# A change to a kernel

A Trainium2 kernel in Tile. Each change is traced through the code before it is run; then its result is given, and at the end why.

## The reference

~~~python
import numpy as np
import jax
import jax.numpy as jnp
def _softmax(x, axis=-1):
    return jax.nn.softmax(x, axis=axis)
def _gelu(x):
    return jax.nn.gelu(x, approximate=True)
def _silu(x):
    return jax.nn.silu(x)
def _sigmoid(x):
    return jax.nn.sigmoid(x)
def _layernorm(x, axis=-1, eps=1e-5):
    m = jnp.mean(x, axis=axis, keepdims=True)
    v = jnp.var(x, axis=axis, keepdims=True)
    return (x - m) / jnp.sqrt(v + eps)
def _scatter_add(tgt, idx, src, axis=0):
    return tgt.at[idx].add(src)
def _segment_sum(src, seg, n):
    return jax.ops.segment_sum(src, seg, n)
kernel_name = 'mk_adj_preln_d1_adj_64_b566e2'
def setup_inputs(seed: int = 0):
    np.random.seed(seed)
    _w = jnp.asarray
    def _rec_inputs():
        import jax
        import jax.numpy as jnp
        _gk = jax.random.key(seed)
        x = -9.806e-05 + 1 * jax.random.normal(jax.random.fold_in(_gk, 1), (4096, 64), jnp.float32)
        _w = (1.0 + jnp.arange(4096, dtype=jnp.float32)) ** -0.5
        _w = _w / _w.mean()
        _pij = jnp.clip(0.00390625 * _w[:, None] * _w[None, :], 0.0, 1.0)
        _a = jax.random.uniform(jax.random.fold_in(_gk, 2), (4096, 4096)) < _pij
        _af = _a.astype(jnp.float32)
        adj = _af
        return x, adj
    x, adj = _rec_inputs()
    def _L0_gnn_setup():
        import jax, jax.numpy as jnp
        import numpy as np
        N, D_IN, D_OUT = (8192, 64, 64)
        MAX_NEIGH = 100
        DECAY = 0.5
        key = jax.random.key(seed)
        k1, k2, k3, k4 = jax.random.split(key, 4)
        stdv = 1.0 / np.sqrt(D_OUT)
        inputs = {'input': jax.random.normal(k1, (N, D_IN), dtype=jnp.float32), 'adj': jax.random.randint(k2, (N, N), 0, 2).astype(jnp.float32), 'weight': jax.random.uniform(k3, (D_IN, D_OUT), minval=-stdv, maxval=stdv, dtype=jnp.float32), 'bias': jax.random.uniform(k4, (D_OUT,), minval=-stdv, maxval=stdv, dtype=jnp.float32)}
        return inputs
    _L0_gnn_all = _L0_gnn_setup()
    _L0_gnn_in = {k: v for k, v in _L0_gnn_all.items() if k in ('weight', 'bias', )}
    del _L0_gnn_all
    return {
        "x": x,
        "adj": adj,
        "L0_gnn_weight": _L0_gnn_in["weight"],
        "L0_gnn_bias": _L0_gnn_in["bias"],
    }
def reference(x, adj, L0_gnn_weight, L0_gnn_bias):
    import jax
    import jax.numpy as jnp
    def _L0_gnn_ref(input, adj, weight, bias):
        import jax, jax.numpy as jnp
        import numpy as np
        N, D_IN, D_OUT = (8192, 64, 64)
        MAX_NEIGH = 100
        DECAY = 0.5
        support = input @ weight
        mask = (adj != 0).astype(support.dtype)
        rank = jnp.cumsum(mask, axis=1)
        deg = rank[:, -1:]
        k = jnp.minimum(deg, float(MAX_NEIGH))
        pos = rank - (deg - k)
        w = mask * jnp.where(pos > 0, DECAY ** (k - pos), 0.0)
        out = w @ support + bias
        return out
    h = jnp.maximum(_layernorm(x, axis=-1), 0.0)
    x = x + _L0_gnn_ref(h, adj, L0_gnn_weight, L0_gnn_bias)
    return x
~~~

## The kernel

This version passes the check below.

~~~python
from contextlib import ExitStack
import concourse.bass as bass
import concourse.tile as tile
from concourse import mybir
from concourse.masks import make_identity
from concourse._compat import with_exitstack
F32 = mybir.dt.float32
F32R = mybir.dt.float32r
BF16 = mybir.dt.bfloat16
F16 = mybir.dt.float16
I8 = mybir.dt.int8
I32 = mybir.dt.int32
U32 = mybir.dt.uint32
U8 = mybir.dt.uint8
AF = mybir.ActivationFunctionType
ALU = mybir.AluOpType
AX = mybir.AxisListType
PE_E, DVE_E, ACT_E, POOL_E = (nc_engine for nc_engine in (
    mybir.EngineType.PE, mybir.EngineType.DVE, mybir.EngineType.Activation, mybir.EngineType.Pool))
MAX_NEIGH = 100
EPS = 1e-5
OFF = 104
SUB = 32
UNIT = 2.0 ** -9
LN2 = 0.6931471805599453
UNITS = [("rows", ((t, 0, 4), (t + 1, 0, 4))) for t in range(0, 30, 2)] + [("columns", ((30, 0, 4), (31, 0, 2), (31, 2, 4)))]
SPANS = {"rows": 8, "columns": 2}
STEP = {0: 2}
U = len(UNITS)
PIECES = [(u, i) for u, (_, pieces) in enumerate(UNITS) for i in range(len(pieces))]
LOADS = []
for u, i in PIECES:
    t, g0, g1 = UNITS[u][1][i]
    step = STEP.get(t, g1 - g0)
    LOADS += [(u, i, k, k + step) for k in range(g0, g1, step)]
DRAINS = [(g, 0, 4, True) for g in range(7)] + [(7, 0, 2, True), (7, 2, 3, True), (7, 3, 4, False)]
STORES = [(0, 0, 16), (1, 0, 12), (1, 12, 14), (1, 14, 15), (1, 15, 16)]
NA, NM, NT, NW, NV, NB = 4, 4, 4, 2, 5, 2
DUE = {
    "fetch": [-686, -126],
    "load": [724, 583, 273, 792, 448, 655, 939, 650, 1013, 730, -119, 964, 1305, 584, 218, 814, 1129, 955, 149, 993, 40,
    765, 956, 78, 684, 958, 306, 922, 424, 450, 164, 71, 1115, 730],
    "load_rest": [-204],
    "turn": [359, 315, 260, 710, 487, 222, 133, -266],
    "turned": [-185, -335, 64, -727, -1045, -251, -968, -881],
    "center": [360, -58, 207, -35],
    "square": [-87, -1268, -175, 619],
    "relu": [-239, 514, 1391, -334],
    "spread": [-680, -580, -580, 15],
    "support": [21, 24, 95, 42],
    "scale": [861, -308, -468, -124],
    "root": [844],
    "power": [174],
    "constants": [-220, -1059],
    "order_of": [1056],
    "count": [1111],
    "counted": [10],
    "first": [-514, -397, -30, -113],
    "second": [-417, 143, 783, 704],
    "convert": [482, 1025, 204, 226, 727, 309, 981, 1114, 367, 687, 1132, 1067, 867, 1749, 1371, 1701, 256, 1583, 1540,
    856, 1257, 1456, 1412, 1612, 1915, 1541, 2485, 1819, 1871, 2184, 1807, 1638, 1616, 2086],
    "flip": [-114, 308, 291, 923, 674, -114, 690, 807, -100, 831, 543, 437, 630, 1887, 1255, 1800, 979, 1228, 961, 744,
    1153, 1971, 1323, 1552, 1990, 1126, 1724, 1289, 2088, 1984, 2223, 1296, 1905, 2123],
    "totals": [-3, 552, -46, 841, 433, 189, 81, 601, 415, -464, -591, 136, 611, 1280, 503, 1008, 578, 335, 987, 424,
    685, 602, 1305, -158, 1197, 1439, 1190, 839, 1469, 919, 1061, 1251, 1091],
    "split": [761, 727, 1045, 717, 751, 769, -156, 772, 17, 1132, 865, 862, 499, 667, 955, 987, 1510, 1187, 1234, 350,
    1194, 1337, 750, 878, 1289, 1830, 1061, 1369, 1498, 1532, 1176, 1109, 1727],
    "suffix": [183, 405, -150, 111, 631, -317, 930, 770, 128, 167, 1286, 587, 1533, 512, 1005, 852, 704, 676, 956, 1751,
    1680, 1362, 1491, 577, 1388, 1268, 1495, 1814, 1765, 1130, 1431, 1709, 2042],
    "clamp": [321, 347, 443, 415, 222, 598, 567, 424, 121, 506, 857, 749, 466, 653, 638, 701, 1299, 997, 674, -57, 972,
    1295, 1419, 477, 1910, 863, 1576, 1079, 584, 801, 1235, 1277, 1913],
    "place": [-25, 778, 16, 550, 117, -32, 40, -6, 92, 41, -143, 48, 468, -231, -158, 1140, 356, 68, 498, 801, 768,
    1322, 971, 1992, 893, 1057, 834, 1829, 1233, 1823, 1881, 1472, 1293],
    "weigh": [-539, -10, 974, 122, -11, -72, 83, 150, 27, 775, 317, 129, -832, -333, -51, 636, 535, 294, 532, 123, 180,
    378, 466, -70, 639, 222, 730, 838, 795, 370, 3, 64, 752, 536, 729, 774, 139, 88, 559, 654, 785, 582, 88, 787, 1053,
    118, 807, 706, 489, 825, 591, 69, 761, 655, 427, 704, 340, 743, -9, 457, 789, 281, 1115, 479, 792, 1172, 665, 313,
    1129, 1711, 790, 1140, 1070, 953, 1054, 509, 1453, 384, 1493, 842, 315, 782, 467, 940, 983, 1433, 1265, 954, 1411,
    876, 1666, 1502, 1255, 848, 803, 1220, 1400, 1237, 1021, 1867, 1311, 858, 1342, 1376, 1740, 1425, 1760, 1471, 2210,
    1505, 1441, 1561, 1791, 1838, 1656, 2274, 2036, 1458, 1383, 852, 799, 1464, 848, 1978, 1179, 1428, 1547, 1352, 796,
    2201, 1653, 1588],
    "aggregate": [405, 292, 97, 611, -155, 1241, -31, 842, 332, 334, 1114, 914, 1063, 882, 706, 826, 632, 748, 1116,
    423, 423, 679, 89, 819, 525, 722, 392, 807, 611, 1238, 1392, -269, 1280, 824, 135, 740, 1044, 980, 682, 959, 368,
    650, 826, 977, 447, 432, 945, 564, 860, 911, 943, 1550, 795, 1481, 1191, 503, 690, 693, 824, 516, 1094, 676, 1580,
    2035, 1092, 1330, 876, 1281, 1390, 1259, 1542, 2317, 1637, 1016, 1566, 1168, 1392, 1083, 962, 1526, 1048, 1123,
    1190, 1017, 661, 1207, 2606, 1891, 1494, 1205, 1663, 1458, 782, 2062, 1503, 2022, 1500, 2071, 2003, 1841, 1219,
    1977, 1613, 827, 1835, 2025, 1748, 1355, 1745, 1953, 2096, 2431, 899, 2009, 1570, 1701, 1819, 1985, 2681, 1641,
    1109, 2260, 2265, 2409, 2272, 1848, 924, 1875],
    "drain": [64, 247, 512, 1185, 1142, 1625, 1534, 1794, 1955, 2201],
    "turn_back": [1333, 1555, 2261, 2462, 2286, 2762, 2419, 1952, 2550, 2777],
    "finish": [403, 912, 821, 1212, 1760, 2467, 1688, 2395, 2803, 2383],
    "store": [10242, 11508, 11343, 11289, 10767],
}
WAIT = 250, 60, 150, 60, 0
PE, DVE, ACT, POOL, SP = range(5)
def width(u, i):
    _, g0, g1 = UNITS[u][1][i]
    return 64 * (g1 - g0)
def offset(u, i):
    return sum(width(u, k) // 2 for k in range(i))
def tasks():
    found = {}
    def task(f, args, engine, due, hold, lag, needs, pool=None):
        if f in DUE:
            due = DUE[f][sum(k[0] == f for k in found)] / 10
        found[f, *args] = f, args, engine, due, hold, lag, needs, pool
    at, when = 6.0, {}
    for u, i in PIECES:
        at += width(u, i) * 5 / 256
        when[u, i] = at
    for r in range(2):
        task("fetch", (r,), SP, 0.5, 0, 0, [])
    def tile_of(n):
        u, i = LOADS[n][:2]
        return UNITS[u][1][i][0]
    for n in range(len(LOADS)):
        task("load", (n,), SP, n, 0, 0, [("convert", m) for m in range(n) if tile_of(m) == tile_of(n) - NA])
    task("load_rest", (), SP, 4, 0, 0, [("load", 2)])
    for h in range(2):
        for t0 in range(0, 16, 4):
            task("turn", (h, t0), PE, 0, 430, 680, [("fetch", h)], ("v", ("turned", h, t0)))
            task("turned", (h, t0), ACT, 0, 480, 640, [("turn", h, t0)])
    for n in range(4):
        task("center", (n,), PE, 1, 860, 1060, [("turned", 1, 12)], ("v", ("relu", n)))
        task("square", (n,), ACT, 1, 480, 640, [("center", n)])
        task("relu", (n,), ACT, 2, 480, 640, [("square", n)])
    for n in range(4):
        task("spread", (n,), PE, 2, 850, 1050, [("square", n)])
    for n in range(4):
        task("support", (n,), PE, 15, 890, 1090, [("relu", n), ("power",)], ("v", ("scale", n)))
        task("scale", (n,), DVE, 10, 610, 730, [("support", n), ("power",)])
    task("root", (), DVE, 3, 480, 600, [("spread", 3)])
    task("power", (), POOL, 3, 2600, 2700, [("root",)])
    task("constants", (0,), DVE, 0, 600, 650, [])
    task("constants", (1,), DVE, 6, 1700, 1750, [])
    task("order_of", (), DVE, 1, 1200, 1250, [("constants", 0)])
    task("count", (), PE, 14, 180, 360, [("order_of",)], ("v", ("counted",)))
    task("counted", (), DVE, 14, 160, 250, [("count",)])
    for i in (0, 2, 1, 3):
        task("first", (i,), ACT, 15, 520, 650, [("scale", i % 2 * 2 + 1), ("support", 3)])
        task("second", (i,), DVE, 15, 610, 740, [("first", i)])
    for n, (u, i, k0, k1) in enumerate(LOADS):
        k = k1 - k0
        due = when[u, i]
        hold = 622 * k + 20
        task("convert", (n,), DVE, due, hold, hold + 170, [("load", n)], ("b", ("flip", n)))
        hold = 268 * k + (60 if UNITS[u][0] == "rows" else 120)
        o = PIECES.index((u, i))
        task("flip", (n,), DVE, due + 2, hold, hold + 120, [("convert", n)] + ([("place", *PIECES[o - NT])] if o >= NT else []))
    for u, i in PIECES:
        kind, pieces = UNITS[u]
        due, w = when[u, i] + 3, width(u, i)
        task("totals", (u, i), PE, due, 470 * w // 512 + 95, 470 * w // 512 + 315, [("flip", n) for n, part in enumerate(LOADS) if part[:2] == (u, i)], ("t", ("split", u, i)))
        task("split", (u, i), ACT, due + 0.5, 2 * w * 833 // 1000 + 50, 2 * w * 833 // 1000 + 190, [("totals", u, i)])
        hold = (650 if kind == "rows" else 350) * w // 256
        task("suffix", (u, i), PE, due + 1, hold, hold + 220, [("split", u, i)], ("t", ("clamp", u, i)))
        task("clamp", (u, i), DVE, due + 1.5, w * 1042 // 1000 + 125, w * 1042 // 1000 + 245, [("suffix", u, i), ("counted",)])
        hold = 750 if w == 256 else 650
        task("place", (u, i), PE, due + 2, hold, hold + 220, [("clamp", u, i), ("constants", 1)], ("v", *[("weigh", u, i, j) for j in range(4)]))
        for j in range(4):
            hold = 4 * w * 833 // 1000 + 52
            needs = [("place", u, i)] + ([("second", j) for j in range(4)] if u == 1 else [])
            task("weigh", (u, i, j), ACT, due + 3 + j, hold, hold + 140, needs, ("w", ("aggregate", u, 7)) if i == j == 0 else None)
    for u, (kind, pieces) in enumerate(UNITS):
        last = len(pieces) - 1
        for k in range(8):
            needs = [("weigh", u, last, 3), ("second", k % 4)] if kind == "rows" else [("weigh", u, last, k // 2), ("second", k // 2)]
            t = pieces[0][0]
            if k == 0 and t % 4 == 0 and t:
                needs += [("drain", d) for d in range(len(DRAINS)) if DRAINS[d][0] == t // 4 - 1]
            task("aggregate", (u, k), PE, when[u, last] + 8 + k, 480, 720, needs)
    for d, (g, i0, i1, on_act) in enumerate(DRAINS):
        u = max(u for u in range(U) if any(g * 4 + i0 <= t < g * 4 + i1 for t, _, _ in UNITS[u][1]))
        due = when[u, len(UNITS[u][1]) - 1] + 15
        k = i1 - i0
        task("drain", (d,), ACT if on_act else DVE, due, 107 * k + 130 if on_act else 134 * k + 125, 107 * k + 270 if on_act else 134 * k + 250, [("aggregate", u, 7)])
        task("turn_back", (d,), PE, due + 1, 109 * k, 109 * k + 230, [("drain", d)], ("t", ("finish", d)))
        task("finish", (d,), DVE, due + 1.5, 2 * (67 * k + 130), 2 * (67 * k + 130) + 60, [("turn_back", d)])
    for s, (r, t0, t1) in enumerate(STORES):
        ends = [d for d, (g, i0, i1, _) in enumerate(DRAINS) if r * 16 + t0 < g * 4 + i1 and g * 4 + i0 < r * 16 + t1]
        task("store", (s,), SP, 1000 + s, 0, 2000, [("finish", d) for d in ends] + [("load", len(LOADS) - 1)])
    return found
SIZES = {"v": NV, "t": NB, "b": NM, "w": NW}
FREE = 1200, 3400, 4000, 5500, 800
FULL = {"place"}
def dma_ns(f, args):
    if f == "fetch":
        return 1250
    u, _, k0, k1 = LOADS[args[0]]
    return (k1 - k0) * (1288 if UNITS[u][0] == "columns" else 1224 if k1 - k0 == 4 else 1247)
def plan():
    todo, kinds = tasks(), {}
    for key, (f, args, engine, *_) in todo.items():
        kinds.setdefault((engine, f), []).append(key)
    ready, free = {None: 0}, list(FREE)
    landed, taken, order = 0, {p: [] for p in SIZES}, []
    while kinds:
        heads = []
        for kind, keys in kinds.items():
            f, args, engine, due, hold, lag, needs, pool = todo[keys[0]]
            if pool:
                needs = needs + (taken[pool[0]] + list(pool[1:]))[:-SIZES[pool[0]]][-len(pool) + 1:]
            if all(r in ready for r in needs):
                heads.append((max([free[engine]] + [ready[r] for r in needs]), due, engine, kind))
        soon, _, engine, _ = min(heads)
        _, at, kind = min((due, at, kind) for at, due, e, kind in heads if e == engine and at <= soon + WAIT[engine])
        key = kinds[kind].pop(0)
        if not kinds[kind]:
            del kinds[kind]
        f, args, _, _, hold, lag, _, pool = todo[key]
        if pool:
            taken[pool[0]] += pool[1:]
        if f in ("load", "fetch"):
            lag = max(landed - at, 2450) + dma_ns(f, args)
            landed = at + lag
        if f in FULL:
            hold, lag = hold + 95, lag + 95
        ready[key] = at + lag + 60
        free[engine] = at + hold
        order.append((at, len(order), hold, engine == PE, f, args))
    return [o[:1] + o[2:] for o in sorted(order, key=lambda o: o[:2])]
@with_exitstack
def kernel_body(
    ctx: ExitStack,
    tc: tile.TileContext,
    x: bass.AP,
    adj: bass.AP,
    weight: bass.AP,
    bias: bass.AP,
    out: bass.AP,
):
    nc = tc.nc
    P = 128
    N, D = x.shape
    B = N // P
    E = 4
    H = 2
    HB = B // H
    RT = N // P
    HT = RT // H
    TG = 4
    W = TG * P
    const = ctx.enter_context(tc.tile_pool(name="const", bufs=1))
    setup = ctx.enter_context(tc.tile_pool(name="setup", bufs=1))
    apool = ctx.enter_context(tc.tile_pool(name="apool", bufs=NA))
    bpool = ctx.enter_context(tc.tile_pool(name="bpool", bufs=NM))
    mpool = ctx.enter_context(tc.tile_pool(name="mpool", bufs=NT))
    wpool = ctx.enter_context(tc.tile_pool(name="wpool", bufs=NW))
    dpool = ctx.enter_context(tc.tile_pool(name="dpool", bufs=1))
    bhpool = ctx.enter_context(tc.tile_pool(name="bhpool", bufs=2))
    opool = ctx.enter_context(tc.tile_pool(name="opool", bufs=1))
    ps_t = ctx.enter_context(tc.tile_pool(name="ps_t", bufs=NB, space=bass.MemoryType.PSUM))
    ps_v = ctx.enter_context(tc.tile_pool(name="ps_v", bufs=NV, space=bass.MemoryType.PSUM))
    ps_a = ctx.enter_context(tc.tile_pool(name="ps_a", bufs=1, space=bass.MemoryType.PSUM))
    adj_v = adj.rearrange("(r p t) n -> p r t n", r=H, t=HT)
    out_v = out.rearrange("(r p t) d -> p r t d", r=H, t=HT)
    xr_v = x.rearrange("(r p t) d -> p r t d", r=H, t=HT)
    quarters = adj.rearrange("(r g p t) (q n) -> r t q p g n", r=H, g=E, t=HT, q=E)
    early = wpool.tile([P, 16 * W], F32R, name="wk").bitcast(F32)
    xt = early[:, 2 * B * D:3 * B * D]
    xs = early[:, :B * D].rearrange("p (b d) -> p b d", d=D)
    rx = early[:, B * D:2 * B * D].rearrange("p (b i) -> p b i", i=P)
    tiles = {}
    xr = const.tile([P, H, HT, D], F32, name="xr")
    def load(n):
        u, i, k0, k1 = LOADS[n]
        kind, pieces = UNITS[u]
        t = pieces[i][0]
        if t not in tiles:
            tiles[t] = apool.tile([P, N], F32, tag="a_sb", name="a_sb")
        if kind == "rows":
            nc.sync.dma_start(tiles[t][:, k0 * N // 4:k1 * N // 4], adj_v[:, t // HT, t % HT, k0 * N // 4:k1 * N // 4])
        else:
            to = tiles[t].rearrange("(q p) (g n) -> q p g n", q=E, g=E)
            for q in range(E):
                nc.sync.dma_start(to[q, :, k0:k1, :], quarters[t // HT, t % HT, q, :, k0:k1, :])
    def fetch(r):
        nc.sync.dma_start(xr[:, r, :, :], xr_v[:, r, :, :])
    w2 = setup.tile([P, H, D], F32, name="w2")
    bias_sb = const.tile([P, 1], F32, name="bias_sb")
    def load_rest():
        nc.sync.dma_start(bias_sb[:D], bias.rearrange("(d o) -> d o", o=1))
    junk = setup.tile([P, 2 * P], BF16, name="junk")
    nc.vector.memset(junk, 0.0)
    nc.vector.memset(w2, 0.0)
    nc.vector.memset(bias_sb, 0.0)
    for h in range(H):
        nc.scalar.dma_start(w2[h * D:(h + 1) * D, h, :], weight)
    pi = setup.tile([P, 6], I32, name="pi")
    nc.gpsimd.iota(pi[:, 0:1], pattern=[[0, 1]], base=0, channel_multiplier=1)
    bits = setup.tile([P, 5], I32, name="bits")
    for i, b in enumerate((4, 96, 3, 31, 24)):
        nc.gpsimd.memset(bits[:, i:i + 1], b)
    thr = setup.tile([P, 4, SUB], F32, name="thr")
    quarter = setup.tile([P, 4, SUB], F32, name="quarter")
    near = const.tile([P, P], F16, name="near")
    rest, far = ({k: const.tile([P, P], F16, name=f"{n}_{k}") for k in ("rows", "columns")} for n in ("rest", "far"))
    past = const.tile([P, P], F16, name="past")
    excess = const.tile([P, 1], F32, name="excess")
    for to, step in ((thr, 1), (quarter, 0)):
        nc.gpsimd.memset(to, 4096.0)
        nc.gpsimd.iota(to[:, :, 4:20], pattern=[[32, 4], [step, 16]], base=0, channel_multiplier=0,
                       allow_small_or_imprecise_dtypes=True)
    idx = setup.tile([P, 2, 4, SUB], F32, name="idx")
    nc.gpsimd.iota(idx, pattern=[[8, 2], [1, 4], [0, SUB]], base=4, channel_multiplier=0, allow_small_or_imprecise_dtypes=True)
    base = 257 * OFF + 1088 * (OFF - SUB + 1)
    fours = setup.tile([P, 2, 4], F32, name="fours")
    nc.gpsimd.iota(fours[:, 0, :], pattern=[[1, 4]], base=20, channel_multiplier=0, allow_small_or_imprecise_dtypes=True)
    for i, c in enumerate((1088 * UNIT, 2.0 ** 23 * UNIT, base * UNIT // 1, base * UNIT % 1)):
        nc.gpsimd.memset(fours[:, 1, i:i + 1], c)
    lane = setup.tile([P, 4, SUB], F32, name="lane")
    nc.gpsimd.iota(lane, pattern=[[0, 4], [1, SUB]], base=0, channel_multiplier=0, allow_small_or_imprecise_dtypes=True)
    ident = const.tile([P, P], F32, name="ident")
    make_identity(nc, ident)
    less = setup.tile([P, H, D], F32, name="less")
    nc.vector.memset(less, 0.0)
    ones = setup.tile([P, H], F32, name="ones")
    nc.vector.memset(ones, 0.0)
    for h in range(H):
        nc.vector.memset(ones[h * D:(h + 1) * D, h:h + 1], 1.0)
    for h in range(H):
        q = slice(h * D, (h + 1) * D)
        nc.vector.tensor_scalar(less[q, h, :], ident[q, q], -1.0 / D, None, op0=ALU.add)
    tri = const.tile([P, P], F16, name="tri")
    nc.gpsimd.memset(tri, 1.0)
    nc.gpsimd.affine_select(out=tri, in_=tri, compare_op=ALU.is_gt, fill=0.0, base=0,
                            pattern=[[-1, P]], channel_multiplier=1)
    nc.gpsimd.affine_select(out=tri.rearrange("p (b l) -> p b l", l=SUB), in_=tri.rearrange("p (b l) -> p b l", l=SUB),
                            compare_op=ALU.is_ge, fill=0.0, base=SUB - 1, pattern=[[SUB, 4], [0, SUB]], channel_multiplier=-1)
    nc.gpsimd.affine_select(out=tri, in_=tri, compare_op=ALU.not_equal, fill=-float(OFF), base=0,
                            pattern=[[-1, P]], channel_multiplier=1)
    band = const.tile([P, 2 * SUB - 4], F16, name="band")
    nc.gpsimd.memset(band, 0.0)
    for q in range(4):
        nc.gpsimd.memset(band[q * SUB:(q + 1) * SUB, SUB - 4 + q:SUB - 3 + q], 257.0)
    over = setup.tile([P, 1], F16, name="over")
    nc.gpsimd.memset(over, -136.0)
    pf = setup.tile([P, 6], F32, name="pf")
    row = pf[:, 4:5]
    where = const.tile([P, 2, P], F16, name="where")
    one = setup.tile([P, 1], F32, name="one")
    used = setup.tile([P, 1], F32, name="used")
    def order_of():
        sub = setup.tile([P, 4], F32, name="sub")
        nc.vector.tensor_scalar(sub[:, 2:3], pf[:, 3:4], 32.0, 1.0, op0=ALU.mult, op1=ALU.add)
        nc.vector.tensor_scalar(sub[:, 3:4], sub[:, 2:3], 1.0, None, op0=ALU.add)
        nc.vector.scalar_tensor_tensor(sub[:, 0:1], pf[:, 1:2], 2.0, sub[:, 2:3], op0=ALU.mult, op1=ALU.add)
        nc.vector.scalar_tensor_tensor(sub[:, 0:1], pf[:, 2:3], 2.0 ** -5, sub[:, 0:1], op0=ALU.mult, op1=ALU.add)
        nc.vector.tensor_scalar(sub[:, 1:2], sub[:, 0:1], 4.0, None, op0=ALU.add)
        nc.vector.tensor_scalar(sub, sub, used, -1.0, op0=ALU.mult, op1=ALU.add)
        at, at4 = (t.rearrange("p j r -> p (j r)") for t in (thr, quarter))
        nc.vector.tensor_scalar(past, at4, sub[:, 2:3], None, op0=ALU.is_lt)
        nc.vector.tensor_scalar(rest["columns"], at, sub[:, 1:2], None, op0=ALU.is_lt)
        nc.vector.tensor_scalar(far["columns"], at4, sub[:, 3:4], None, op0=ALU.is_lt)
        nc.vector.scalar_tensor_tensor(near, at, sub[:, 0:1], rest["columns"], op0=ALU.is_lt, op1=ALU.subtract)
        for to in (rest, far):
            nc.vector.tensor_sub(to["rows"], to["columns"], past)
    def constants(n):
        if n == 0:
            nc.vector.tensor_tensor(pi[:, 1:], pi[:, 0:1].to_broadcast([P, 5]), bits, op=ALU.bitwise_and)
            nc.vector.tensor_copy(pf, pi)
            nc.vector.tensor_scalar(used, pf[:, 5:6], 8.0, None, op0=ALU.is_equal)
            nc.vector.tensor_scalar(one, row, 20.0, -1.0, op0=ALU.is_ge, op1=ALU.mult)
        elif n == 1:
            col = setup.tile([P, 5], F32, name="col")
            nc.vector.scalar_tensor_tensor(col[:, :4], fours[:, 0, :], row, fours[:, 1, :], op0=ALU.is_equal, op1=ALU.mult)
            nc.vector.reduce_sum(col[:, 4:5], col[:, 1:4], axis=AX.X)
            fixed = setup.tile([P, 4, SUB], F32, name="fixed")
            nc.vector.tensor_scalar(fixed, lane, col[:, 0:1], col[:, 4:5], op0=ALU.mult, op1=ALU.add)
            row4 = setup.tile([P, 1], F32, name="row4")
            nc.vector.tensor_scalar(row4, row, -4.0, None, op0=ALU.add)
            pick = setup.tile([P, 2, P], F32, name="pick")
            idx_v = idx.rearrange("p a j l -> p a (j l)")
            nc.vector.tensor_scalar(pick, idx_v, row, 2.0 ** -8, op0=ALU.is_equal, op1=ALU.mult)
            nc.vector.scalar_tensor_tensor(pick, idx_v, row4, pick, op0=ALU.is_equal, op1=ALU.add)
            nc.vector.scalar_tensor_tensor(where, pick, 256 * UNIT,
                                           fixed.rearrange("p j l -> p (j l)").unsqueeze(1).to_broadcast([P, 2, P]),
                                           op0=ALU.mult, op1=ALU.add)
    hr = const.tile([P, B, 2, D], F32R, name="hr")
    sq = xs.rearrange("p (b s) d -> p b (s d)", s=2)
    none = ps_a.tile([P, W], F32, tag="acc", name="none")
    def warm(n):
        for i in range(n):
            nc.tensor.matmul(none[:, :2 * P], junk[:, :P], junk, start=True, stop=True)
    pxs, ns = {}, {}
    def turn(h, t0):
        pv = pxs[h, t0] = ps_v.tile([P, P, 4], F32, tag="v", name="px")
        for t in range(4):
            nc.tensor.transpose(pv[:D, :, t], xr[:, h, t0 + t, :], ident)
    def turned(h, t0):
        to = xt.rearrange("d (p t) -> d p t", t=HT)[h * D:(h + 1) * D, :, t0:t0 + 4]
        nc.scalar.activation(to, pxs.pop((h, t0))[:D], AF.Copy)
    def center(n):
        pxs[n] = ps_v.tile([P, W], F32, tag="v", name="pc")
        nc.tensor.matmul(pxs[n], less.rearrange("p h d -> p (h d)"), xt[:, n * W:(n + 1) * W], start=True, stop=True)
    def square(n):
        nc.scalar.activation(sq[:, 4 * n:4 * n + 4, :], pxs[n].rearrange("p (b l) -> p b l", b=4), AF.Square, scale=D ** -0.5)
    def relu(n):
        nc.scalar.activation(rx[:, 4 * n:4 * n + 4, :], pxs.pop(n).rearrange("p (b l) -> p b l", b=4), AF.Relu)
    def spread(n):
        if n == 0:
            pxs["var"] = ps_a.tile([P, W], F32, tag="acc", name="pd")
        for b in range(4 * n, 4 * n + 4):
            nc.tensor.matmul(pxs["var"][:, H * b:H * (b + 1)], sq[:, b, :], ones, start=True, stop=True)
    def root():
        var, ns["y"], ns["t"] = (setup.tile([P, HB, H], F32, name=n) for n in ("var", "y", "t"))
        nc.vector.tensor_scalar(var, pxs.pop("var")[:, :HB * H].rearrange("p (b h) -> p b h", h=H), EPS, 2.0 ** -76, op0=ALU.add, op1=ALU.mult)
        nc.vector.tensor_scalar(ns["y"].bitcast(I32), var.bitcast(I32), 1, None, op0=ALU.logical_shift_right)
        nc.vector.tensor_scalar(ns["y"].bitcast(I32), ns["y"].bitcast(I32), -1.0, 1597463007.0, op0=ALU.mult, op1=ALU.add)
        ns["v"] = var
    def power():
        y, t, v = ns["y"], ns["t"], ns["v"]
        nc.gpsimd.tensor_scalar(v, v, -0.5, None, op0=ALU.mult)
        for i in range(3):
            nc.gpsimd.tensor_tensor(t, y, y, op=ALU.mult)
            nc.gpsimd.tensor_tensor(t, t, v, op=ALU.mult)
            nc.gpsimd.tensor_scalar(t, t, 1.5, None, op0=ALU.add)
            nc.gpsimd.tensor_tensor(y, y, t, op=ALU.mult)
    def support(n):
        pp = pxs["s", n] = ps_v.tile([P, 4, H, D], F32, tag="v", name="pp")
        for b in range(4):
            nc.tensor.matmul(pp[:, b, :, :], rx[:, 4 * n + b, :], w2.rearrange("p h d -> p (h d)"), start=True, stop=True)
    def scale(n):
        nc.vector.tensor_mul(xs.rearrange("p (h b) d -> p b h d", h=H)[:, 4 * n:4 * n + 4, :, :], pxs.pop(("s", n)),
                             ns["y"][:, 4 * n:4 * n + 4, :].unsqueeze(3).to_broadcast([P, 4, H, D]))
    def piece(i):
        return slice(i * HB // 2, (i + 1) * HB // 2)
    def first(i):
        nc.scalar.activation(hr[:, piece(i), 0, :], xs[:, piece(i), :], AF.Copy)
    def second(i):
        nc.vector.tensor_sub(hr[:, piece(i), 1, :], xs[:, piece(i), :], hr[:, piece(i), 0, :].bitcast(F32))
    def count():
        pxs["count"] = ps_v.tile([P, W], F32, tag="v", name="pn")
        nc.tensor.matmul(pxs["count"][:, :1], near, over, start=True, stop=True)
    def counted():
        nc.vector.tensor_scalar(excess, pxs.pop("count")[:, :1], one, None, op0=ALU.add)
    masks, words, wts, accs, pts, sums8, behind, vs = {}, {}, {}, {}, {}, {}, {}, {}
    def convert(n):
        u, i, k0, k1 = LOADS[n]
        t, k = UNITS[u][1][i][0], 2 * (k1 - k0)
        words[n] = bpool.tile([P, HT // 2 * P, E], U8, name="m8")
        m_v = words[n][:, :k * P, :].rearrange("p (k q) e -> p k e q", q=P)
        a_v = tiles[t][:, k0 * N // 4:k1 * N // 4].rearrange("p (k e q) -> p k e q", e=E, q=P)
        nc.vector.tensor_scalar(m_v, a_v, 0.0, 64.0, op0=ALU.not_equal, op1=ALU.add)
    def flip(n):
        u, i, k0, k1 = LOADS[n]
        kind, pieces = UNITS[u]
        k = 2 * (k1 - k0)
        if (u, i) not in masks:
            masks[u, i] = mpool.tile([P, 4, W // 2, 2], F16, name="mt")
        to = masks[u, i].rearrange("p c i e -> p c (i e)").bitcast(F32)[:, :, :width(u, i)]
        m_v = words.pop(n).rearrange("p q e -> p (q e)").bitcast(F32)[:, :k * P].rearrange("p (k c l) -> p k c l", c=4, l=SUB)
        if kind == "rows":
            nc.vector.transpose(to.rearrange("p c (h r) -> p h c r", r=SUB)[:, 2 * k0:2 * k1], m_v)
        else:
            to = to.rearrange("p c (h g r) -> p h g c r", h=2, r=SUB)
            g0 = pieces[i][1]
            for h in range(2):
                nc.vector.transpose(to[:, h, k0 - g0:k1 - g0], m_v[:, h::2])
    def totals(u, i):
        w = width(u, i)
        tot = pts[u, i, "n"] = ps_t.tile([P, W], F32, tag="t", name="tot")
        for a in range(2):
            for c in range(4):
                nc.tensor.matmul(tot[SUB * c:SUB * (c + 1), :w], band[:, SUB - 12 - 4 * a:2 * SUB - 12 - 4 * a],
                                 masks[u, i][:, c, :w, a], start=(a == 0), stop=(a == 1), skip_group_check=True)
    def split(u, i):
        w = width(u, i)
        sums8[u, i] = dpool.tile([P, 2, W // 2], F16, name="sums8")
        nc.scalar.activation(sums8[u, i][:, :, :w], pts.pop((u, i, "n"))[:, :w].bitcast(U8).rearrange("p (i f) -> p f i", f=4)[:, :2, :],
                             AF.Copy, bias=-136.0)
    def suffix(u, i):
        kind, w = UNITS[u][0], width(u, i)
        px = pts[u, i, "s"] = ps_t.tile([P, W], F32, tag="t", name="ps")
        one8, all8 = (sums8[u, i][:, f, :w] for f in range(2))
        todo = [(px[:, :w], near, one8), (px[:, :w], rest[kind], all8)]
        n = w // SPANS[kind]
        todo += [(px[:, :w - d * n], far[kind], all8[:, d * n:]) for d in range(1, SPANS[kind])]
        if kind == "columns":
            todo += [(px[:, n:w], past, all8[:, :n])]
        for k, (o, l, m) in enumerate(todo):
            nc.tensor.matmul(o, l, m, start=(k == 0), stop=(k == len(todo) - 1), skip_group_check=True)
    def clamp(u, i):
        w = width(u, i)
        behind[u, i] = bhpool.tile([P, W // 2], F16, name="behind")
        nc.vector.tensor_scalar(behind[u, i][:, :w], pts.pop((u, i, "s"))[:, :w], excess, float(MAX_NEIGH), op0=ALU.subtract, op1=ALU.min)
    def place(u, i):
        w = width(u, i)
        for j in range(4):
            vs[u, i, j] = ps_v.tile([P, W], F32, tag="v", name="v")
        for a in range(2):
            for j in range(4):
                q = slice(SUB * j, SUB * (j + 1))
                nc.tensor.matmul(vs[u, i, j][:, a * w:(a + 1) * w], where[q, a, :], behind[u, i][q, :w],
                                 start=(a == 0), stop=False, skip_group_check=True)
        for c in range(4):
            for j in range(4):
                q = slice(SUB * j, SUB * (j + 1))
                nc.tensor.matmul(vs[u, i, j][SUB * c:SUB * (c + 1), :2 * w], tri[q, q],
                                 masks[u, i][q, c, :w, :].rearrange("p i a -> p a i"), start=False, stop=True, skip_group_check=True)
    def weigh(u, i, j):
        kind, pieces = UNITS[u]
        if u not in wts:
            wts[u] = wpool.tile([P, 16 * W], F32R, name="wk")
        w = width(u, i)
        v = vs.pop((u, i, j))[:, :2 * w].bitcast(U8).rearrange("p (x r f) -> p f x r", f=4, x=2 * SPANS[kind])[:, :2]
        if kind == "rows":
            to = wts[u].rearrange("p (s x i j r) -> p i j s x r", s=2, x=16, i=2, j=4)[:, i, j]
        else:
            at = offset(u, i)
            to = wts[u].rearrange("p (j s x n) -> p j s x n", j=4, s=2, x=4)[:, j, :, :, at:at + w // 2]
        nc.scalar.activation(to, v, AF.Exp, scale=-LN2, bias=-38.0 * LN2)
    def aggregate(u, k):
        kind, pieces = UNITS[u]
        t = pieces[0][0]
        g, at = t // TG, t % TG * P
        if g not in accs:
            accs[g] = ps_a.tile([P, W], F32, tag="acc", name="acc")
        if kind == "rows":
            wk = wts[u].rearrange("p (s a h n) -> p s a h n", s=2, a=2, h=8)
            a = k // 4
            todo = [(h * 4 + 2 * a + s, wk[:, s, a, h, :]) for h in (k % 4 * 2, k % 4 * 2 + 1) for s in range(2)]
        else:
            wk = wts[u].rearrange("p (j s a h n) -> p j s a h n", j=4, s=2, a=2, h=2)
            j, a = k // 2, k % 2
            todo = [(j * 8 + h * 4 + 2 * a + s, wk[:, j, s, a, h, :]) for h in range(2) for s in range(2)]
        for m, (b, w) in enumerate(todo):
            nc.tensor.matmul(accs[g][:, at:at + 2 * P], hr[:, b, :, :].rearrange("p s d -> p (s d)"), w, start=(k == m == 0),
                             stop=(k == 7 and m == 3), skip_group_check=True)
    sums = {}
    def drain(d):
        g, i0, i1, on_act = DRAINS[d]
        w = (i1 - i0) * P
        sums[d] = opool.tile([P, W], F32, name="acc_sb") if on_act else opool.tile([P, P], F32, name="acc_part")
        if on_act:
            nc.scalar.activation(sums[d][:, :w], accs[g][:, i0 * P:i1 * P], AF.Identity, bias=bias_sb)
        else:
            nc.vector.tensor_scalar(sums[d][:, :w], accs[g][:, i0 * P:i1 * P], bias_sb, None, op0=ALU.add)
    def turn_back(d):
        g, i0, i1, _ = DRAINS[d]
        pts["o", d] = ps_t.tile([P, TG, 2, D], F32, tag="t", name="po")
        for k in range(i1 - i0):
            nc.tensor.transpose(pts["o", d][:, k, :, :].rearrange("p s d -> p (s d)"), sums[d][:, k * P:(k + 1) * P], ident)
    def finish(d):
        g, i0, i1, _ = DRAINS[d]
        t = slice((g * TG + i0) % HT, (g * TG + i0) % HT + i1 - i0)
        o = xr[:, g * TG // HT, t, :]
        po = pts.pop(("o", d))
        nc.vector.tensor_add(o, po[:, :i1 - i0, 0, :], o)
        nc.vector.tensor_add(o, po[:, :i1 - i0, 1, :], o)
    def store(s):
        r, t0, t1 = STORES[s]
        nc.sync.dma_start(out_v[:, r, t0:t1, :], xr[:, r, t0:t1, :])
    does = {f.__name__: f for f in (
        load, fetch, load_rest, constants, order_of, count, counted, turn, turned, center, square, relu, spread, root, power,
        support, scale, first, second, convert, flip, totals, split, suffix, clamp, place, weigh, aggregate,
        drain, turn_back, finish, store)}
    end = 1200
    for at, hold, on_pe, f, args in plan():
        if on_pe:
            if end is not None and at - end > 700:
                warm(int(at - end) // 215)
            end = None if f == "spread" or end is None else at + hold
        does[f](*args)
    last = {}
    for i in nc.cur_bb.bb.instructions:
        if i.engine in (PE_E, DVE_E, ACT_E, POOL_E):
            if i.engine in last:
                tc.add_manual_dep(i, last[i.engine], mybir.DependencyInfo(
                    mybir.DependencyClass.NoSync, mybir.DependencyReason.DATA), reason="program order")
            last[i.engine] = i.name
_INS = ['x', 'adj', 'L0_gnn_weight', 'L0_gnn_bias']
_OUTS = [((4096, 64), 'float32')]
def kernel(**inputs):
    import numpy as _np
    import concourse.bacc as _bacc
    import concourse.tile as _tile
    from concourse import mybir as _mybir
    from concourse.bass_utils import run_bass_kernel_spmd as _run
    nc = _bacc.Bacc("TRN2", target_bir_lowering=False, num_devices=1)
    arrays, args = {}, []
    for name in _INS:
        a = _np.ascontiguousarray(inputs[name])
        arrays[f"in_{name}_dram"] = a
        args.append(nc.dram_tensor(f"in_{name}_dram", a.shape, _mybir.dt.from_np(a.dtype), kind="ExternalInput").ap())
    for i, (shape, dtype) in enumerate(_OUTS):
        dt = _mybir.dt.from_np(_np.dtype(dtype))
        args.append(nc.dram_tensor(f"out_{i}_dram", shape, dt, kind="ExternalOutput").ap())
    with _tile.TileContext(nc) as tc:
        kernel_body(tc, *args)
    r = _run(nc, [arrays], core_ids=[0])
    got = tuple(r.results[0][f"out_{i}_dram"] for i in range(len(_OUTS)))
    return got[0]
~~~

## The check

Each version is built for the chip and then run in the instruction-level simulator with its race detector on. The run must end, and the outputs must be finite and agree with the reference within bounds. A version can fail by a data race, a semaphore race, a deadlock, NaN or inf, wrong values, a read of memory that it has not written, or a refusal by the build. The simulator fills memory that was never written with NaN and refuses most reads of bytes that still belong to an earlier tile. Tile gives a tile its slot at its first write; tiles of one tag take their slots in the order in which the code first writes them, while other ready work may be reordered; a deadlock over slots is found when the kernel is built. The race detector takes semaphore waits and drains, with what follows from them, as order. Queue order serves between TensorE's matmuls and transposes, except in the row-tile case below; on another engine it does not order a compute instruction's write after an earlier compute instruction's read, whatever the distance. It also counts as data races, when nothing orders them, two engines on one PSUM bank and 32-partition quadrant, reads included; two matmuls from different row tiles of one tiling mode into one bank and quadrant; and two Pool instructions in which different Q7 cores both read or both write the same 16 partitions, the cores being counted from each operand's start partition. A wait on an engine's compute instruction covers its earlier compute instructions. Most reads of SBUF or PSUM bytes last written under another tensor's name are refused, padding included.

## Change 1, to the kernel above

~~~diff
--- before.py
+++ after.py
@@ -36,60 +36,7 @@
 DRAINS = [(g, 0, 4, True) for g in range(7)] + [(7, 0, 2, True), (7, 2, 3, True), (7, 3, 4, False)]
 STORES = [(0, 0, 16), (1, 0, 12), (1, 12, 14), (1, 14, 15), (1, 15, 16)]
 NA, NM, NT, NW, NV, NB = 4, 4, 4, 2, 5, 2
-DUE = {
-    "fetch": [-686, -126],
-    "load": [724, 583, 273, 792, 448, 655, 939, 650, 1013, 730, -119, 964, 1305, 584, 218, 814, 1129, 955, 149, 993, 40,
-    765, 956, 78, 684, 958, 306, 922, 424, 450, 164, 71, 1115, 730],
-    "load_rest": [-204],
-    "turn": [359, 315, 260, 710, 487, 222, 133, -266],
-    "turned": [-185, -335, 64, -727, -1045, -251, -968, -881],
-    "center": [360, -58, 207, -35],
-    "square": [-87, -1268, -175, 619],
-    "relu": [-239, 514, 1391, -334],
-    "spread": [-680, -580, -580, 15],
-    "support": [21, 24, 95, 42],
-    "scale": [861, -308, -468, -124],
-    "root": [844],
-    "power": [174],
-    "constants": [-220, -1059],
-    "order_of": [1056],
-    "count": [1111],
-    "counted": [10],
-    "first": [-514, -397, -30, -113],
-    "second": [-417, 143, 783, 704],
-    "convert": [482, 1025, 204, 226, 727, 309, 981, 1114, 367, 687, 1132, 1067, 867, 1749, 1371, 1701, 256, 1583, 1540,
-    856, 1257, 1456, 1412, 1612, 1915, 1541, 2485, 1819, 1871, 2184, 1807, 1638, 1616, 2086],
-    "flip": [-114, 308, 291, 923, 674, -114, 690, 807, -100, 831, 543, 437, 630, 1887, 1255, 1800, 979, 1228, 961, 744,
-    1153, 1971, 1323, 1552, 1990, 1126, 1724, 1289, 2088, 1984, 2223, 1296, 1905, 2123],
-    "totals": [-3, 552, -46, 841, 433, 189, 81, 601, 415, -464, -591, 136, 611, 1280, 503, 1008, 578, 335, 987, 424,
-    685, 602, 1305, -158, 1197, 1439, 1190, 839, 1469, 919, 1061, 1251, 1091],
-    "split": [761, 727, 1045, 717, 751, 769, -156, 772, 17, 1132, 865, 862, 499, 667, 955, 987, 1510, 1187, 1234, 350,
-    1194, 1337, 750, 878, 1289, 1830, 1061, 1369, 1498, 1532, 1176, 1109, 1727],
-    "suffix": [183, 405, -150, 111, 631, -317, 930, 770, 128, 167, 1286, 587, 1533, 512, 1005, 852, 704, 676, 956, 1751,
-    1680, 1362, 1491, 577, 1388, 1268, 1495, 1814, 1765, 1130, 1431, 1709, 2042],
-    "clamp": [321, 347, 443, 415, 222, 598, 567, 424, 121, 506, 857, 749, 466, 653, 638, 701, 1299, 997, 674, -57, 972,
-    1295, 1419, 477, 1910, 863, 1576, 1079, 584, 801, 1235, 1277, 1913],
-    "place": [-25, 778, 16, 550, 117, -32, 40, -6, 92, 41, -143, 48, 468, -231, -158, 1140, 356, 68, 498, 801, 768,
-    1322, 971, 1992, 893, 1057, 834, 1829, 1233, 1823, 1881, 1472, 1293],
-    "weigh": [-539, -10, 974, 122, -11, -72, 83, 150, 27, 775, 317, 129, -832, -333, -51, 636, 535, 294, 532, 123, 180,
-    378, 466, -70, 639, 222, 730, 838, 795, 370, 3, 64, 752, 536, 729, 774, 139, 88, 559, 654, 785, 582, 88, 787, 1053,
-    118, 807, 706, 489, 825, 591, 69, 761, 655, 427, 704, 340, 743, -9, 457, 789, 281, 1115, 479, 792, 1172, 665, 313,
-    1129, 1711, 790, 1140, 1070, 953, 1054, 509, 1453, 384, 1493, 842, 315, 782, 467, 940, 983, 1433, 1265, 954, 1411,
-    876, 1666, 1502, 1255, 848, 803, 1220, 1400, 1237, 1021, 1867, 1311, 858, 1342, 1376, 1740, 1425, 1760, 1471, 2210,
-    1505, 1441, 1561, 1791, 1838, 1656, 2274, 2036, 1458, 1383, 852, 799, 1464, 848, 1978, 1179, 1428, 1547, 1352, 796,
-    2201, 1653, 1588],
-    "aggregate": [405, 292, 97, 611, -155, 1241, -31, 842, 332, 334, 1114, 914, 1063, 882, 706, 826, 632, 748, 1116,
-    423, 423, 679, 89, 819, 525, 722, 392, 807, 611, 1238, 1392, -269, 1280, 824, 135, 740, 1044, 980, 682, 959, 368,
-    650, 826, 977, 447, 432, 945, 564, 860, 911, 943, 1550, 795, 1481, 1191, 503, 690, 693, 824, 516, 1094, 676, 1580,
-    2035, 1092, 1330, 876, 1281, 1390, 1259, 1542, 2317, 1637, 1016, 1566, 1168, 1392, 1083, 962, 1526, 1048, 1123,
-    1190, 1017, 661, 1207, 2606, 1891, 1494, 1205, 1663, 1458, 782, 2062, 1503, 2022, 1500, 2071, 2003, 1841, 1219,
-    1977, 1613, 827, 1835, 2025, 1748, 1355, 1745, 1953, 2096, 2431, 899, 2009, 1570, 1701, 1819, 1985, 2681, 1641,
-    1109, 2260, 2265, 2409, 2272, 1848, 924, 1875],
-    "drain": [64, 247, 512, 1185, 1142, 1625, 1534, 1794, 1955, 2201],
-    "turn_back": [1333, 1555, 2261, 2462, 2286, 2762, 2419, 1952, 2550, 2777],
-    "finish": [403, 912, 821, 1212, 1760, 2467, 1688, 2395, 2803, 2383],
-    "store": [10242, 11508, 11343, 11289, 10767],
-}
+DUE = {}
 WAIT = 250, 60, 150, 60, 0
 PE, DVE, ACT, POOL, SP = range(5)
 def width(u, i):
@@ -129,7 +76,7 @@
         task("support", (n,), PE, 15, 890, 1090, [("relu", n), ("power",)], ("v", ("scale", n)))
         task("scale", (n,), DVE, 10, 610, 730, [("support", n), ("power",)])
     task("root", (), DVE, 3, 480, 600, [("spread", 3)])
-    task("power", (), POOL, 3, 2600, 2700, [("root",)])
+    task("power", (), DVE, 3, 950, 1000, [("root",)])
     task("constants", (0,), DVE, 0, 600, 650, [])
     task("constants", (1,), DVE, 6, 1700, 1750, [])
     task("order_of", (), DVE, 1, 1200, 1250, [("constants", 0)])
@@ -187,6 +134,10 @@
         return 1250
     u, _, k0, k1 = LOADS[args[0]]
     return (k1 - k0) * (1288 if UNITS[u][0] == "columns" else 1224 if k1 - k0 == 4 else 1247)
+def rows_of(f, args):
+    w = width(*args[:2]) if f in ("totals", "suffix", "place") else 0
+    return {"turn": 512, "center": 2048, "support": 2048, "totals": 2 * w, "suffix": 5 * w, "place": 4 * w, "aggregate": 1024,
+            "turn_back": 256}.get(f, 0)
 def plan():
     todo, kinds = tasks(), {}
     for key, (f, args, engine, *_) in todo.items():
@@ -216,8 +167,17 @@
             hold, lag = hold + 95, lag + 95
         ready[key] = at + lag + 60
         free[engine] = at + hold
-        order.append((at, len(order), hold, engine == PE, f, args))
-    return [o[:1] + o[2:] for o in sorted(order, key=lambda o: o[:2])]
+        order.append((at, len(order), hold, engine, f, args))
+    spent, end, result = [], 1200, []
+    for at, _, hold, engine, f, args in sorted(order):
+        idle = 0
+        if engine == PE:
+            recent = sum(rows for when, rows in spent if when > at - 3400)
+            idle = max(0, min(int((at - end) * 0.6) // 110, (3400 - recent) // 256))
+            spent += [(at, rows_of(f, args) + 256 * idle)]
+            end = at + hold
+        result.append((at, idle, f, args))
+    return result
 @with_exitstack
 def kernel_body(
     ctx: ExitStack,
@@ -270,9 +230,8 @@
         if kind == "rows":
             nc.sync.dma_start(tiles[t][:, k0 * N // 4:k1 * N // 4], adj_v[:, t // HT, t % HT, k0 * N // 4:k1 * N // 4])
         else:
-            to = tiles[t].rearrange("(q p) (g n) -> q p g n", q=E, g=E)
-            for q in range(E):
-                nc.sync.dma_start(to[q, :, k0:k1, :], quarters[t // HT, t % HT, q, :, k0:k1, :])
+            nc.sync.dma_start(tiles[t].rearrange("(q p) (g n) -> q p g n", q=E, g=E)[:, :, k0:k1, :],
+                              quarters[t // HT, t % HT, :, :, k0:k1, :])
     def fetch(r):
         nc.sync.dma_start(xr[:, r, :, :], xr_v[:, r, :, :])
     w2 = setup.tile([P, H, D], F32, name="w2")
@@ -377,10 +336,10 @@
                                            op0=ALU.mult, op1=ALU.add)
     hr = const.tile([P, B, 2, D], F32R, name="hr")
     sq = xs.rearrange("p (b s) d -> p b (s d)", s=2)
-    none = ps_a.tile([P, W], F32, tag="acc", name="none")
+    idle = [ps_a.tile([P, W], F32, tag="acc", name="none")]
     def warm(n):
-        for i in range(n):
-            nc.tensor.matmul(none[:, :2 * P], junk[:, :P], junk, start=True, stop=True)
+        for i in range(n if idle else 0):
+            nc.tensor.matmul(idle[0][:, :2 * P], junk[:, :P], junk, start=not accs, stop=not accs, skip_group_check=True)
     pxs, ns = {}, {}
     def turn(h, t0):
         pv = pxs[h, t0] = ps_v.tile([P, P, 4], F32, tag="v", name="px")
@@ -409,12 +368,10 @@
         ns["v"] = var
     def power():
         y, t, v = ns["y"], ns["t"], ns["v"]
-        nc.gpsimd.tensor_scalar(v, v, -0.5, None, op0=ALU.mult)
         for i in range(3):
-            nc.gpsimd.tensor_tensor(t, y, y, op=ALU.mult)
-            nc.gpsimd.tensor_tensor(t, t, v, op=ALU.mult)
-            nc.gpsimd.tensor_scalar(t, t, 1.5, None, op0=ALU.add)
-            nc.gpsimd.tensor_tensor(y, y, t, op=ALU.mult)
+            nc.vector.tensor_tensor(t, y, y, op=ALU.mult)
+            nc.vector.scalar_tensor_tensor(t, v, -0.5, t, op0=ALU.mult, op1=ALU.mult)
+            nc.vector.scalar_tensor_tensor(y, t, 1.5, y, op0=ALU.add, op1=ALU.mult)
     def support(n):
         pp = pxs["s", n] = ps_v.tile([P, 4, H, D], F32, tag="v", name="pp")
         for b in range(4):
@@ -526,10 +483,12 @@
         for m, (b, w) in enumerate(todo):
             nc.tensor.matmul(accs[g][:, at:at + 2 * P], hr[:, b, :, :].rearrange("p s d -> p (s d)"), w, start=(k == m == 0),
                              stop=(k == 7 and m == 3), skip_group_check=True)
+        idle[:] = [accs[g]]
     sums = {}
     def drain(d):
         g, i0, i1, on_act = DRAINS[d]
         w = (i1 - i0) * P
+        idle.clear()
         sums[d] = opool.tile([P, W], F32, name="acc_sb") if on_act else opool.tile([P, P], F32, name="acc_part")
         if on_act:
             nc.scalar.activation(sums[d][:, :w], accs[g][:, i0 * P:i1 * P], AF.Identity, bias=bias_sb)
@@ -554,12 +513,8 @@
         load, fetch, load_rest, constants, order_of, count, counted, turn, turned, center, square, relu, spread, root, power,
         support, scale, first, second, convert, flip, totals, split, suffix, clamp, place, weigh, aggregate,
         drain, turn_back, finish, store)}
-    end = 1200
-    for at, hold, on_pe, f, args in plan():
-        if on_pe:
-            if end is not None and at - end > 700:
-                warm(int(at - end) // 215)
-            end = None if f == "spread" or end is None else at + hold
+    for at, spare, f, args in plan():
+        warm(spare)
         does[f](*args)
     last = {}
     for i in nc.cur_bb.bb.instructions:
~~~

### Trace

1. The hunks, in order.
- `DUE = {}`: every task falls back to its formula `due`, so the emission order from `plan()` changes. Pools v, t, b, w are affected.
- `power` moves from POOL to DVE in the task table.
- New `rows_of`. `plan()` now returns `(at, idle, f, args)`, with `idle` computed for PE tasks.
- `load` for "columns": four DMAs over q become one, with SBUF view q p g n.
- `none` becomes `idle = [ps_a.tile(... tag="acc", name="none")]`. `warm` writes `idle[0][:, :256]` with `start=not accs`.
- `power()`: twelve Pool ops plus the scaling by -0.5 become nine DVE ops.
- `aggregate` sets `idle[:] = [accs[g]]`; `drain` does `idle.clear()`.
- The final loop drops the `end = None if f == "spread"` cut-off and calls `warm(spare)` before each task.

2. `DUE`. In `task`, `if f in DUE` is false, so the passed `due` stays. Does an empty table leave `plan()` unable to proceed? `needs` and the pool rule are unchanged, and each kind's queue still goes in its own order. For place, `needs + (taken["v"] + 4 names)[:-5][-4:]` still demands that the earlier v readers be done. The v users before it (turn, center, support, count) are released by ACT or DVE tasks that take no v slot. The ordering changes, with no cycle visible in these needs.

3. `power` on DVE. Old: v' = -0.5v, t = y², t = t·v', t += 1.5, y = y·t. New: t = y·y, t = (v·-0.5)·t, y = (t+1.5)·y. Same value up to rounding. Operands are fp32 SBUF tiles with immediates, at most two tensor inputs, all legal on DVE. Does the in-place chain race on one engine? The Trainium skill's VectorE page says DRAIN does not make a same-engine read-after-write safe, so a semaphore is needed. These are tracked tiles, and Tile generates the waits. Closed.

4. The columns load. Dim 0 of the SBUF view is q, stepping 32 partitions, and dim 1 is p, stepping one partition. Is that addressable? The Trainium skill's DMA page says that an SBUF-side pattern whose non-leading dim steps whole partitions mis-addresses on the chip. On the SBUF side q and p together step evenly over the 128 partitions, but on the DRAM side q steps 1024 elements and p steps 16·4096, so they do not fold there. Whether the builder folds or splits this is not in the printed lines. It stays a possible fault, touching only tiles 30 and 31 at the end.

5. Who holds the `acc` slot first? `ps_a` has `bufs=1`, and `none`, `pd` and every `acc` share tag "acc". First trip on PE: `end = 1200`, `FREE[SP] = 800`. `fetch(0)` runs at 800 with lag 2450+1250 = 3700, so it is ready at 4560. `turn(0,0)` has at = 4560. `idle = min(int(3360*0.6)//110, 3400//256)` = min(18, 13) = 13. So `warm(13)` writes `none` first, and `none` takes the only slot.

6. Next the spreads. `spread(0)` runs `pxs["var"] = ps_a.tile(... name="pd")` and then writes it. That write needs `none`'s slot released, and the release depends on all accessors of `none`. Does any access to `none` come after `spread(0)` in the code? Before the change, `end = None if f == "spread" or end is None` stopped all warming there. Now only `drain` clears the list and only `aggregate` replaces it. Neither `spread` nor `root` touches `idle`. So from `spread(0)` to the first `aggregate(0,0)`, any positive `idle` emits matmuls into the old `none`.

7. Is `idle` positive in that interval on this plan? SP: the second fetch lands at 5750. Load 0 (k 0..2 of tile 0) lands at 5750+2·1247 = 8244, load 1 at 10738, load 2 (tile 1, four quarters) at 10738+4·1224 = 15634. `aggregate(0,0)` needs `("weigh", 0, 1, 3)`, that is tile 1 through convert (hold 2508), flip, totals, split, suffix, clamp, place and four weighs of 905, so it is later than 25 µs. Spreads follow the turns and centers, soon after about 10 µs.

8. PE work available between them: four supports of 890, count of 180, and totals, suffix and place for tile 0 (565, 650, 845) and tile 1 (the same). That is roughly 8 µs of hold inside about 15 µs.
Take the gap before `totals(0,1)`: it cannot start before 15634+60+2508+170+60 for convert, then 1132+120+60 for flip, hence after 19.7 µs.
Tile 0 is loaded by 10.7 µs, so its chain and the supports are likely finished some µs earlier.
The cap `(3400 - recent)//256` blocks warming only when `recent` exceeds 3144. With the supports (2048 each) more than 3.4 µs old, tile 0's three tasks total 512+1280+1024 = 2816 rows, so even all of them together leave 584, giving 2.
The gaps between totals, suffix and place (waiting on split, 617 lag, and clamp, 512 lag) also exceed the 184 ns needed for one matmul.
Then from place(0,1) to aggregate(0,0), PE waits for four ACT weighs of 905 each, about 3.7 µs, with only later units' pieces to fill it. A positive count occurs in this interval.

9. Could the scheduler move these warms ahead of `spread(0)`? The last loop of the body adds `tc.add_manual_dep(i, last[i.engine], ...)` from each PE instruction to the previous one in program order. So `warm` must follow `spread(0)`'s matmuls. `spread(0)` waits for the slot of `none`, whose release waits for that `warm`. That is a cycle. It does not depend on timing, only on a positive count existing.

10. Are the later warms sound? With `accs` non-empty they use `start=False` and zeros. After `aggregate(1,0)` with `start=True` at columns 256:512, the PSUM page says the whole bank's bits are cleared, so a later zero matmul into columns 0:256 overwrites instead of adding. Any warm between `aggregate(odd u, 0)` and that group's `drain` would wipe two finished tiles. During the burst of eight aggregates `recent` is far above 3144, so this is only possible, not certain. The outcome would be finite wrong values, but it needs a kernel that gets built.

11. Warms after `drain`: `idle.clear()` empties the list, and `range(n if idle else 0)` does nothing until the next `aggregate`. The next `acc` therefore meets no late accessor of the old one. Closed. The missing counterpart is the hand-over from `none` to `pd`.

12. Ranking. The slot cycle between `none` and `pd` is met at build and follows from the program order. Zeroing columns 0:256 and the columns load would come only later. The forecast is that the build finds a deadlock over the single `acc` slot.

Verdict before the run: it deadlocks (chance of passing: 4 in 100).

### Result

The version deadlocked.

~~~text
DeadlockException: Deadlock detected!
Tile pd_296 (needed by I-297, InstMatmult from kernel.py::362) is waiting for a slot of tag 'acc' of pool 'ps_a' (bufs=1); all of that tag's slots are held by none_165.
Tile a_sb_400 (needed by I-401, InstDMACopy from kernel.py::231) is waiting for a slot of tag 'a_sb' (without tag= or offset=, a tile's tag is its name) of pool 'apool' (bufs=4); all of that tag's slots are held by a_sb_173, a_sb_175, a_sb_282, a_sb_319.
If the tiles on a line above must be live at the same time, raise bufs= for their tag or give some of them another tag.
  line 543, in kernel: with _tile.TileContext(nc) as tc:
~~~

## Trying a fix

Steps 6 to 9 found it: `pd_296`, first written by I-297, wants the one `acc` slot that `none_165` keeps for warms queued after it; `a_sb_400` likely waits behind that. `spread` must end those warms. Step 10's overwrite needs warms kept to the columns last started.

~~~diff
--- before.py
+++ after.py
@@ -337,8 +337,8 @@
     hr = const.tile([P, B, 2, D], F32R, name="hr")
     sq = xs.rearrange("p (b s) d -> p b (s d)", s=2)
-    idle = [ps_a.tile([P, W], F32, tag="acc", name="none")]
+    idle = [ps_a.tile([P, W], F32, tag="acc", name="none")[:, :2 * P]]
     def warm(n):
         for i in range(n if idle else 0):
-            nc.tensor.matmul(idle[0][:, :2 * P], junk[:, :P], junk, start=not accs, stop=not accs, skip_group_check=True)
+            nc.tensor.matmul(idle[0], junk[:, :P], junk, start=not accs, stop=not accs, skip_group_check=True)
     pxs, ns = {}, {}
     def turn(h, t0):
@@ -358,4 +358,5 @@
     def spread(n):
         if n == 0:
+            idle.clear()
             pxs["var"] = ps_a.tile([P, W], F32, tag="acc", name="pd")
         for b in range(4 * n, 4 * n + 4):
@@ -484,5 +485,5 @@
             nc.tensor.matmul(accs[g][:, at:at + 2 * P], hr[:, b, :, :].rearrange("p s d -> p (s d)"), w, start=(k == m == 0),
                              stop=(k == 7 and m == 3), skip_group_check=True)
-        idle[:] = [accs[g]]
+        idle[:] = [accs[g][:, at:at + 2 * P]]
     sums = {}
     def drain(d):
~~~

With the list empty from `spread(0)` to the first `aggregate`, `none` has no accessor behind `pd`, so the slot passes on. Later warms add zero to columns whose bits that unit's first matmul has set, and finished columns stay untouched. The deadlock may have hidden a fault in the single columns load, whose SBUF view steps partitions in dim 1, or in the new order; the load is the main risk. Chance of passing: 77 in 100.

The patched version was refused by the build.

~~~text
ValueError: Unable to balance aps with more than 3 dims for APs a_sb_2180 and in_adj_dram with shapes [4, 128, 1, 1024] and [4, 32, 4, 1024]; aps [[131072, 4], [1024, 128], [1, 1], [1, 1024]] and [[1024, 4], [65536, 32], [2097152, 4], [1, 1024]]
  Generated at kernel.py:233
  line 544, in kernel: with _tile.TileContext(nc) as tc:
~~~

### A second try, on top of the first

The first fault is gone: no deadlock over `acc` shows. The one it hid is the columns load of step 4, left in by the first patch. The message names line 233: `a_sb_2180` has aps [131072, 4] and [1024, 128], where q steps 32 rows of 4096 elements and p with g is folded into 128 runs of 1024. `in_adj_dram` has q at 1024, p at 65536 and g at 2097152, each a separate step, beside the run of 1024. That is four dims, and the build balances three at most. The single `dma_start` set it off. A repair has to take q out of the pattern: one DMA per q leaves p, g and n, and makes the partitions dim 0 of the SBUF side, which the Trainium skill's DMA page asks for.

~~~diff
--- before.py
+++ after.py
@@ -231,6 +231,7 @@
             nc.sync.dma_start(tiles[t][:, k0 * N // 4:k1 * N // 4], adj_v[:, t // HT, t % HT, k0 * N // 4:k1 * N // 4])
         else:
-            nc.sync.dma_start(tiles[t].rearrange("(q p) (g n) -> q p g n", q=E, g=E)[:, :, k0:k1, :],
-                              quarters[t // HT, t % HT, :, :, k0:k1, :])
+            to = tiles[t].rearrange("(q p) (g n) -> q p g n", q=E, g=E)
+            for q in range(E):
+                nc.sync.dma_start(to[q, :, k0:k1, :], quarters[t // HT, t % HT, q, :, k0:k1, :])
     def fetch(r):
         nc.sync.dma_start(xr[:, r, :, :], xr_v[:, r, :, :])
~~~

Each DMA now covers 32 partitions of one q, with p, g and n on the DRAM side, so three dims remain; the kernel before the change loaded these tiles with the same lines. The four writes go to disjoint partitions. What remains open is the order that the empty `DUE` gives, the warms with `start=False` beside drains, and `power` on DVE, none of which has yet been run to the end. Chance of passing: 88 in 100.

The patched version passed the check.

The pass confirms that `spread(0)` can clear `idle` and that the columns load builds with one DMA per q; the patched version was not run on a chip. The faults are cured, but the second try takes back the merged columns load: its lines are those of the kernel before the change, four DMAs in place of one. For the build's limit alone, "A repair has to take q out of the pattern" is too strong: one DMA per g also leaves three DRAM dims, q, p and n. If the SBUF side of that form is split to match q and p, it steps partitions in dim 1, against which the Trainium skill's DMA page warns. No run tested the column guard alone.

## Why change 1 failed

Tile releases a slot after all accessors of its tile, and the closing `tc.add_manual_dep` loop fixes the order on PE, DVE, ACT and POOL. A filler write queued behind the next tile's first write therefore closes a cycle. That is how Tile allocates; the late warm is not named in the message and follows from the code. The earlier kernel had the same `pd` line, protected by `end = None if f == "spread"`.

The second rule is the build's: it does not balance two DMA patterns that keep more than three dims. The four DMAs over q kept the earlier load within that.

On a chip. The build stops while the instructions are being ordered, so no program exists and nothing reaches a chip.

The trace in hindsight. Right cause; steps 6 and 9 decided it.
Step 5: "`fetch(0)` runs at 800 with lag 2450+1250 = 3700, so it is ready at 4560" is false. Load 0 has due 0 against 0.5 and goes first, so `fetch(0)` is ready at 7054; the 13 warms stand.
Step 7: "second fetch lands at 5750", "lands at 8244" for load 0: true values 8244 and 5744.
Step 8: totals "565" is 330, "617" is 616, clamp "512" is 511, "weighs of 905" are 904; work is 7390, not "roughly 8 µs". Step 7 repeats "905". Step 8 also lists `count` as work between the spreads and the aggregate, but it is planned at 10494, before `spread(0)`, so 7210 of the 7390 lies in that interval.
Step 7 also puts the spreads "soon after about 10 µs": the centers wait for the last `turned`, ready at 11854, and `spread(0)` is planned at 15294. Step 8's "its chain and the supports are likely finished some µs earlier" than 19.7 µs is therefore false: `spread(3)` is ready at 18954, and the supports wait for `root` and `power`, so none starts before 20674. A positive count still occurs, for example between `totals(0,0)` and `suffix(0,0)`, where PE idles for 956 ns.
Step 4 left the columns load open; the first try's run showed that the build refuses it, and the patched version uses one DMA per q. For step 10's hazard, the patched version keeps warms to the columns last started.

To carry over. When a change lets filler writes into a tile continue past a former cut-off, check the later tile that takes over its slot, which with `bufs=1` is the next tile of the same tag: no access to the old tile may follow, in enforced program order, the first write of the new one. When it merges DMAs, count the dims that are left on each side.
